# A change to a kernel

A Trainium2 kernel in raw Bass. Each change is traced through the code before it is run; then its result is given, and at the end why.

## The inputs

From the reference program:

~~~python
kernel_name = 'mk_flamingo_gated_d2_seqx_r8_0d72a5'
~~~

The reference program's inputs, by name, type and shape:

~~~text
x: float32 [4, 256, 256]
ctx_1024: float32 [4, 256, 128]
g_xattn: float32 [2]
g_ffn: float32 [2]
L0_xattn_in_proj_w: float32 [256, 128]
L0_xattn_conv_w: float32 [256, 4]
L0_xattn_conv_b: float32 [256]
L0_xattn_x_proj_w: float32 [40, 256]
L0_xattn_dt_proj_w: float32 [256, 8]
L0_xattn_dt_proj_b: float32 [256]
L0_xattn_A_log: float32 [256, 16]
L0_xattn_D: float32 [256]
L0_ffn_w1: float32 [1024, 256]
L0_ffn_w2: float32 [256, 1024]
L1_xattn_Wq: float32 [256, 2048]
L1_xattn_Wk: float32 [128, 2048]
L1_xattn_Wv: float32 [128, 2048]
L1_xattn_Wo: float32 [2048, 256]
L1_xattn_gq: float32 [128]
L1_xattn_gk: float32 [128]
L1_ffn_gate_weight: float32 [8, 256]
L1_ffn_w_gate: float32 [8, 176, 256]
L1_ffn_w_up: float32 [8, 176, 256]
L1_ffn_w_down: float32 [8, 256, 176]
L1_ffn_sw_gate: float32 [352, 256]
L1_ffn_sw_up: float32 [352, 256]
L1_ffn_sw_down: float32 [256, 352]
~~~

## The kernel

This version passes the check below. Parts that the changes do not touch are left out, as marked.

~~~python
from contextlib import ExitStack
import numpy as np
import concourse.bass as bass
from concourse import mybir
F32 = mybir.dt.float32
F32R = mybir.dt.float32r
BF16 = mybir.dt.bfloat16
U32 = mybir.dt.uint32
ALU = mybir.AluOpType
ACT = mybir.ActivationFunctionType
AX = mybir.AxisListType
P = 128
B, S, DM = 4, 256, 256
DC = 128
T = B * S
NT = T // P
DI, NS, TAPS, DR = 256, 16, 4, 8
PAD = 4
CH = P // NS
ST = DI // CH
JT = P // CH
INNER = 1024
FT0 = INNER // P
H = 16
E, F, FS = 8, 176, 352
FALL = E * F + FS
FT = -(-FALL // P)
FTR = E * F // P
EPS = 1e-5
MAGIC = 12582912.0
NSUM_LAG = 3
PIECE_LAG = 2
FIRST_HEAD = 6
PT_LAG, U_LAG = 2, 3
GRP = 4
RING = 3
LEAD = -13.4
END = 16 * B + FIRST_HEAD + U_LAG + 1.2
ORDER = [(0, 0), (1, 0), (0, 1), (1, 1)] + [(ft, c) for ft in range(2, FT) for c in range(2)]
def plan():
    for p in range(16 * B):
        yield p, "piece", p
        yield p + .82, "key_norm", p
        yield p + PIECE_LAG + .42, "piece_T", p
    for n in range(16 * B):
        t = n + FIRST_HEAD
        yield t + .22, "scores", n
        yield t + .22, "head_max", n
        yield t + PT_LAG + .52, "probs_T", n
        yield t + U_LAG + .81, "values", n
        yield t + U_LAG + 1.62, "project_out", n
    for b in range(B):
        t = LEAD if b == 0 else 16 * (b - 1) + 2.6
        yield t, "f_stat", b
        yield t + .5, "f_norm", b
        yield t + 1, "f_quant", b
        yield t + 2, "f_xqT", b
        for a in range(2):
            i, ti = 2 * b + a, t + 3 + 3 * a
            yield ti, "f_up", i
            yield ti + 1.5, "f_peak", i
            yield ti + 2.2, "f_scale", i
            yield ti + 3.2, "f_round", i
            yield ti + 4, "f_hT", i
            yield ti + 5, "f_down", i
        yield t + 11.5, "a_stat", b
        yield t + 12, "a_xn", b
        yield t + 13, "a_lnT", b
        t = 16 * (b + 1) + FIRST_HEAD + U_LAG + .6
        late = .4 if b < B - 1 else 0
        yield t + .3, "m_stat", b
        yield t + .6, "m_xn", b
        yield t + 1, "m_T", b
        yield t + 2, "m_route", b
        yield t + 2.4, "m_pick", b
        yield t + 2.5 + late, "m_weight", b
        yield t + 2.6 + 2 * late, "m_spread", b
        yield t + (4 if b < B - 1 else 3), "m_cwT", b
    for g in range(4):
        yield LEAD + 4.5 + g, "G", g
    yield END - 2, "w_split", 0
    yield END - 1.8, "w_split", 1
    yield END - 1.5, "x_split", 0
    yield END + 1.5, "x_split", 1
    for m, (ft, c) in enumerate(ORDER):
        yield END + m, "gate", m
        yield END + m + .27, "up", m
        yield END + m + .54, "cw", m
        yield END + m + 1.7, "down", m
        if c == 1 and ft + 2 < FT:
            yield END + m + 1.75, "w_split", ft + 2
AFTER = {
    "act": {"piece": .25, "scores": .40, "probs_T": .13, "f_up": .1, "f_stat": 0, "G": .2, "a_lnT": .1, "m_route": .2,
            "x_split": 0, "w_split": 0, "gate": .3, "cw": .4},
    "dve": {"piece": .65, "head_max": .23, "scores": .65, "piece_T": .13, "values": .2, "project_out": .2, "f_xqT": .1,
            "f_hT": .1, "f_down": .2, "a_lnT": .25, "m_T": .1, "m_route": .1, "m_cwT": .1, "x_split": .1, "w_split": .15,
            "up": .3, "cw": .22},
    "pool": {"piece_T": .3, "f_norm": .2, "piece": .40, "scores": .68, "cw": .5, "f_peak": 0, "f_stat": .2, "a_stat": .2, "m_stat": .2},
}
def in_order(engine, mine):
    after = AFTER.get(engine, {})
    for _, name, k in sorted(((t + after.get(name, 0), name, k) for t, name, k in plan() if name in mine), key=lambda e: e[0]):
        mine[name](k)
def build(nc, d):
    with ExitStack() as ctx:
        def sb(name, shape, dt=F32):
            return ctx.enter_context(nc.sbuf_tensor(name, shape, dt))
        def sem(name):
            return ctx.enter_context(nc.semaphore(name))
        ps = ctx.enter_context(nc.psum_tensor("ps", [P, 8, 512], F32))
        x = sb("x", [P, NT, DM])
        ctxn = sb("ctxn", [P, NT, DC])
        ctxH = sb("ctxH", [P, B, PAD + S], F32R)
        ctxL = sb("ctxL", [P, B, PAD + S], F32R)
        inT = sb("inT", [P, DI])
        cstage = sb("cstage", [P, 2048])
        u = sb("u", [P, 2, T])
        xp = sb("xp", [P, 2, 2 * P + DR])
        bcz = sb("bcz", [P, 4096])
        rA = sb("rA", [P, 8192], F32R)
        rK = sb("rK", [P, 4096], F32R)
        sel = sb("sel", [P, 8, P], F32R)
        nwin = sb("nwin", [P, 2 * P - CH])
        work = sb("work", [P, 9216])
        stage = sb("stage", [P, 6144])
        w12q = sb("w12q", [P, 2, 2048], BF16)
        G = sb("G", [P, H, DM])
        xT = sb("xT", [P, 2, 2, 2, S], F32R)
        ident = sb("ident", [P, P])
        identb = sb("identb", [P, P], BF16)
        ones = sb("ones", [P, P])
        small = sb("small", [P, 64])
        acol = sb("acol", [P, ST])
        nacol = sb("nacol", [P, ST])
        dtw = sb("dtw", [DR, DI])
        ec = sb("ec", [P, 2, 3])
        gates = sb("gates", [P, 4])
        tg = sb("tg", [P, 4])
        gqk = sb("gqk", [P, 2])
        gkq = sb("gkq", [P, 1])
        st6 = sb("st6", [P, NT, 6])
        mv = sb("mv", [P, NT, 2])
        ve = sb("ve", [P, NT])
        rstd = sb("rstd", [P, NT])
        nb8 = sb("nb8", [P, NT])
        phalf = sb("phalf", [P, 32])
        nhalf = sb("nhalf", [P, 32])
        q8 = sb("q8", [P, 10, NT])
        wsum = sb("wsum", [P, 2])
        mw = sb("mw", [P, 2])
        iw = sb("iw", [P, 2])
        k2 = sb("k2", [P, 1])
        rr = sb("rr", [P, 4, GRP])
        rv = sb("rv", [P, 4, GRP])
        rq = sb("rq", [P, RING, GRP, 2])
        hs = sb("hs", [P, 4, 8])
        gw = sb("gw", [P, 2, E])
        iota8 = sb("iota8", [P, E])
        cwR = sb("cwR", [P, 2, E], F32R)
        rti = sb("rti", [P, NT, E], U32)
        cwb = cstage[:, 0:TAPS * DI].rearrange("p (j e) -> p j e", j=TAPS)
        wc = cstage[:, 1024:2048].rearrange("p (j e) -> p j e", j=TAPS)
        wcH = rK[:, 0:1024].rearrange("p (j e) -> p j e", j=TAPS)
        wcL = rK[:, 2048:3072].rearrange("p (j e) -> p j e", j=TAPS)
        Bs, Cs = bcz[:, 0:T], bcz[:, T:2 * T]
        sz = bcz[:, 2 * T:4 * T].rearrange("p (i l) -> p i l", i=NT)
        XD = rA[:, 0:4096].rearrange("p (s t) -> p s t", s=4)
        XU = rA[:, 4096:8192].rearrange("p (s t) -> p s t", s=4)
        ctxTr = work[:, 0:T]
        selr = work[:, T:2 * T].rearrange("p (j m) -> p j m", j=8)
        dab = [work[:, 2048:3072], cstage[:, 0:1024]]
        dex = [work[:, 3072:4096], cstage[:, 1024:2048]]
        dlt = [work[:, 4096:5120], stage[:, 4096:5120]]
        dre = [work[:, 5120:6144], stage[:, 5120:6144]]
        dtl = work[0:DR, 8192:9216]
        dA = [work[:, i * T:(i + 1) * T] for i in (0, 1)]
        dBu = [work[:, i * T:(i + 1) * T] for i in (2, 3)]
        hb = [work[:, i * T:(i + 1) * T] for i in (4, 5)]
        hC = [work[:, i * T:(i + 1) * T] for i in (6, 7, 8)]
        wraw = [stage[:, 0:2048], stage[:, 2048:4096]]
        yg = stage[:, 4096:6144].rearrange("p (t n) -> p t n", t=2)
        uf = u[:, :, :].rearrange("p a n -> p (a n)")
        g1 = bcz[:, 0:1024]
        g2 = [bcz[:, 1024:2048], bcz[:, 2048:3072]]
        hq = bcz[:, 3072:3584].bitcast(BF16)
        hT = bcz[:, 3584:4096].bitcast(BF16).rearrange("p (k t) -> p k t", k=FT0)
        xl = uf[:, 0:512].rearrange("p (i c) -> p i c", i=2)
        xq = uf[:, 512:768].bitcast(BF16).rearrange("p (i c) -> p i c", i=2)
        xqT = uf[:, 768:1024].bitcast(BF16).rearrange("p (k t) -> p k t", k=2)
        w1q = w12q[:, 0, :].rearrange("p (k f) -> p k f", k=2)
        w2q = w12q[:, 1, :].rearrange("p (k o) -> p k o", k=FT0)
# ... lines 192 to 202 left out
        PT = [work[:, 5120 + 512 * i:5632 + 512 * i].rearrange("p (k q) -> p k q", k=2) for i in range(3)]
# ... lines 204 to 238 left out
        def _(sp):
            sp.dma_start(inT[:, :], d["inT"]).then_inc(s["ld_wc"], 16)
            sp.dma_start(cstage[:, 0:1024], d["cw"].partition_broadcast(P)).then_inc(s["ld_wc"], 16)
            sp.dma_start(ctxTr, d["ctxT"]).then_inc(s["ld_ctxT"], 16)
            sp.dma_start(ec[:, :, :], d["ec"]).then_inc(s["ld_small"], 16)
# ... lines 244 to 273 left out
        def three(pe, out, pairs):
            terms = [(a, r) for aH, aL, rH, rL in pairs for a, r in ((aH, rH), (aH, rL), (aL, rH))]
            for n, (a, r) in enumerate(terms):
                last = pe.matmul(out, a, r, start=(n == 0), stop=(n == len(terms) - 1))
            return last
        @block.tensor
        def _(pe):
# ... lines 281 to 297 left out
            def xproj(c0, m, bank):
                for hf in range(2):
                    for k in range(2):
                        last = pe.matmul(ps[0:m, bank + hf, :], xp[:, k, c0:c0 + m], u[:, k, 512 * hf:512 * hf + 512],
                                         start=(k == 0), stop=(k == 1))
                last.then_inc(s["xproj_done"], 1)
# ... lines 304 to 315 left out
            def nsum(t):
                et, jj = divmod(t, JT)
                pe.wait_ge(s["hc_done"], t + 1)
                if t == JT:
                    pe.wait_ge(s["yevac"], 1)
                for hf in range(2):
                    last = pe.matmul(ps[:, 6 + hf, :], nwin[:, P - CH - CH * jj:2 * P - CH - CH * jj],
                                     hC[t % 3][:, 512 * hf:512 * hf + 512], start=(jj == 0), stop=(jj == JT - 1))
                last.then_inc(s["nsum_done"], 1)
# ... lines 325 to 356 left out
            def take(bank, sem_, value):
                pe.wait_ge(s[free[bank][0]], free[bank][1])
                free[bank] = (sem_, value)
            def f_xqT(b):
                pe.wait_ge(s["fq"], b + 1)
                take(7, "fqT_evac", b + 1)
                for k in range(2):
                    for i in range(2):
                        last = pe.transpose(ps[:, 7, :].bitcast(BF16)[:, k * S + i * P:k * S + i * P + P],
                                            xq[:, i, k * P:k * P + P], identb[:, :])
                last.then_inc(s["fqT_done"], 1)
            def f_up(i):
                pe.wait_ge(s["fqT_evac"], i // 2 + 1)
                pe.wait_ge(s["wq_done"], 6)
                for n in range(2):
                    take(6 + n, "g1_done", 2 * i + n + 1)
                    for k in range(2):
                        last = pe.matmul(ps[:, 6 + n, :], xqT[:, k, (i % 2) * P:(i % 2) * P + P],
                                         w1q[:, k, 512 * n:512 * n + 512], start=(k == 0), stop=(k == 1))
                    last.then_inc(s["mm1_done"], 1)
            def f_hT(i):
                pe.wait_ge(s["fhq"], i + 1)
                take(7, "fT_evac", i + 1)
                for k in range(FT0):
                    last = pe.transpose(ps[:, 7, :].bitcast(BF16)[:, k * P:k * P + P], hq[:, k * P:k * P + P], identb[:, :])
                last.then_inc(s["fT_done"], 1)
            def f_down(i):
                pe.wait_ge(s["fT_evac"], i + 1)
                take(6, "x2_done", i + 1)
                for k in range(FT0):
                    last = pe.matmul(ps[:, 6, 0:DM], hT[:, k, :], w2q[:, k, :], start=(k == 0), stop=(k == FT0 - 1))
                last.then_inc(s["mm2_done"], 1)
            def value_out(g):
                if g == 0:
                    pe.wait_ge(s["ld_wo"], 16)
                    pe.wait_ge(s["ld_wv"], 16)
                    pe.wait_ge(s["x1_done"], B)
                for n in (2 * g, 2 * g + 1):
                    if n >= 2:
                        pe.wait_ge(s["G_evac"], n - 1)
                    for a in range(2):
                        last = pe.matmul(ps[:, 4 + n % 2, a * DM:(a + 1) * DM], WvT[:, 2 * n + a, :], G[:, 2 * n + a, :],
                                         start=True, stop=True)
                    last.then_inc(s["G_done"], 1)
            def a_lnT(b):
                pe.wait_ge(s["axn"], 2 * b + 2)
                take(7, "axTL", b + 1)
                for k in range(2):
                    for i in range(2):
                        last = pe.transpose(ps[:, 7, k * S + i * P:k * S + i * P + P], xn[:, i, k * P:k * P + P], ident[:, :])
                last.then_inc(s["axT_done"], 1)
            def piece(p):
                b, r = divmod(p, 16)
                g, kind = divmod(r, 4)
                take(6, "raw_done", p + 1)
                if kind < 2:
# ... lines 413 to 416 left out
                    last = three(pe, ps[:, 6, :], [(ctxH[:, b, a_], ctxL[:, b, a_], WkH[:, n_], WkL[:, n_])])
                else:
                    pe.wait_ge(s["axTH"], b + 1)
                    pe.wait_ge(s["axTL"], b + 1)
# ... lines 421 to 427 left out
                last.then_inc(s["piece_done"], 1)
            def piece_T(p):
                G_, kind = divmod(p, 4)
                j = 2 * G_ + kind % 2
                if kind < 2:
# ... lines 433 to 436 left out
                    last.then_inc(s["pT_done"], 1)
                else:
                    pe.wait_ge(s["psq_done"], p + 1)
                    take(7, "qst", j + 1)
                    for a in range(4):
                        last = pe.matmul(ps[:, 7, a:a + 1], psq[kind][:, a * P:a * P + P], ones[:, 0:1], start=True, stop=True)
                    last.then_inc(s["qsum_done"], 1)
            def scores(n):
                G_, a = divmod(n, GRP)
                if a == 0:
                    pe.wait_ge(s["pT_evac"], 2 * G_ + 2)
                    pe.wait_ge(s["raw_done"], 4 * G_ + 4)
                if n >= 2:
                    pe.wait_ge(s["exps"], 2 * (n - 1))
                for qt in range(2):
                    last = pe.matmul(ps[:, n % 2, qt * S:qt * S + S], qT[:, G_ % RING, a, qt * P:qt * P + P],
                                     kT[:, G_ % RING, a, :], start=True, stop=True)
                last.then_inc(s["sc_done"], 1)
            def probs_T(n):
                pe.wait_ge(s["pnorm_done"], n + 1)
                if n >= 2:
                    pe.wait_ge(s["PT_evac"], n - 1)
                for kt in range(2):
                    for qt in range(2):
                        last = pe.transpose(ps[:, 2 + n % 2, kt * S + qt * P:kt * S + qt * P + P],
                                            Pb[n % 4][:, qt, kt * P:kt * P + P], ident[:, :])
                last.then_inc(s["PT_done"], 1)
            def values(n):
                b = n // H
                if n == 0:
                    pe.wait_ge(s["G_evac"], H // 2)
                    pe.wait_ge(s["ld_ctxn"], 48)
                pe.wait_ge(s["PT_evac"], n + 1)
                if n >= 1:
                    pe.wait_ge(s["U_evac"], n)
                for kt in range(2):
                    last = pe.matmul(ps[:, 4, 0:S], ctxn[:, 2 * b + kt, :], PT[n % 3][:, kt, :], start=(kt == 0), stop=(kt == 1))
                last.then_inc(s["U_done"], 1)
            def project_out(n):
                b, h = divmod(n, H)
                pe.wait_ge(s["U_evac"], n + 1)
                if h == 0 and b >= 1:
                    pe.wait_ge(s["x3_done"], b)
                for qt in range(2):
                    last = pe.matmul(ps[:, 5, qt * DM:qt * DM + DM], Us[n % 3][:, qt * P:qt * P + P], G[:, h, :],
                                     start=(h == 0 and qt == 0), stop=(h == H - 1), skip_group_check=True)
                last.then_inc(s["y_done"], 1)
            def m_T(b):
                pe.wait_ge(s["mxn"], 2 * b + 2)
                take(7, "mxT_evac", b + 1)
                for k in range(2):
                    for i in range(2):
                        last = pe.transpose(ps[:, 7, k * S + i * P:k * S + i * P + P], xm[:, i, k * P:k * P + P], ident[:, :])
                last.then_inc(s["mxT_done"], 1)
            def m_route(b):
                pe.wait_ge(s["mxT_evac"], b + 1)
                take(7, "rexp", 2 * b + 2)
                for i in range(2 * b, 2 * b + 2):
                    for k in range(2):
                        last = pe.matmul(ps[:, 7, i * E:i * E + E], xmf[:, k, i * P:i * P + P], gw[:, k, :],
                                         start=(k == 0), stop=(k == 1))
                last.then_inc(s["rl_done"], 1)
            def m_cwT(b):
                pe.wait_ge(s["cw_ready"], b + 1)
                take(7, "cwT_evac", b + 1)
                for i in range(2):
                    last = pe.transpose(ps[0:64, 7, i * P:i * P + P], cwHL[:, i, :], ident[:, :])
                last.then_inc(s["cwT_done"], 1)
            def product(m, which, bank):
                ft, c = ORDER[m]
                rows = min(P, FALL - ft * P)
                t_ = slice(c * 512, c * 512 + 512)
                return three(pe, ps[0:rows, bank, :],
                             [(wH[ft % 2][:, 256 * which + k * P:256 * which + k * P + rows],
                               wL[ft % 2][:, 256 * which + k * P:256 * which + k * P + rows],
                               xmH[:, k, t_], xmL[:, k, t_]) for k in range(2)])
            def gate(m):
                ft, c = ORDER[m]
                if m == 0:
# ... lines 516 to 525 left out
                product(m, 0, 4).then_inc(s["gate_mm"], 1)
            def up(m):
                if m >= 1:
                    pe.wait_ge(s["m1_done"], m)
                product(m, 1, 5).then_inc(s["up_mm"], 1)
            def cw(m):
                ft, c = ORDER[m]
                t_ = slice(c * 512, c * 512 + 512)
                if ft < FTR:
                    pe.wait_ge(s["cwc"], c + 1)
                    if m >= 1:
                        pe.wait_ge(s["m2_done"], m)
                    pe.matmul(ps[:, 6, :], esel[:, ft * P:ft * P + P], cwT[:, t_], start=True, stop=True).then_inc(s["cw_mm"], 1)
            def down(m):
                ft, c = ORDER[m]
                rows = min(P, FALL - ft * P)
# ... lines 542 to 545 left out
                for tt in range(4):
                    i = 4 * c + tt
                    a_ = slice(tt * P, tt * P + P)
                    terms = ((hH[m % 3], wH[ft % 2]), (hH[m % 3], wL[ft % 2]), (hL[m % 3], wH[ft % 2]))
                    for z, (a, w) in enumerate(terms):
                        last = pe.matmul(ps[:, i // 2, (i % 2) * DM:(i % 2) * DM + DM], a[0:rows, a_], w[0:rows, 512:768],
                                         start=(ft == 0 and z == 0 and i % 2 == 0), stop=(ft == FT - 1 and z == 2),
                                         skip_group_check=True)
                last.then_inc(s["down_done"], 1)
            mine = dict(piece=piece, scores=scores, piece_T=piece_T, probs_T=probs_T, project_out=project_out, values=values,
                        f_xqT=f_xqT, f_up=f_up, f_hT=f_hT, f_down=f_down, G=value_out, a_lnT=a_lnT, m_T=m_T, m_route=m_route,
                        m_cwT=m_cwT, gate=gate, up=up, cw=cw, down=down)
            in_order("pe", mine)
        @block.scalar
        def _(act):
# ... lines 561 to 578 left out
            def soft_abs(et):
                act.wait_ge(s["dpre_done"], et + 1)
                act.activation(dab[et], ps[:, 2 + 2 * et:4 + 2 * et, :].rearrange("p a n -> p (a n)"), ACT.Abs,
                               bias=ec[:, et, 1:2]).then_inc(s["dabs"], 1)
            def soft_exp(et):
                act.wait_ge(s["dabs"], et + 1)
                act.activation(dex[et], dab[et], ACT.Exp, scale=-1.0).then_inc(s["dexp"], 1)
            def soft_ln(et):
                act.wait_ge(s["done_1p"], et + 1)
                act.activation(dlt[et], dab[et], ACT.Ln).then_inc(s["dln"], 1)
            def soft_hi(et, half):
                r_ = slice(64 * half, 64 * half + 64)
                act.wait_ge(s["ddelta"], 2 * et + 1)
                act.copy(XD[r_, 2 * et + half, :], dlt[et][r_]).then_inc(s["dhi_done"], 1)
                act.wait_ge(s["ddelta"], 2 * et + 2)
                act.copy(XU[r_, 2 * et + half, :], dab[et][r_]).then_inc(s["dhi_done"], 1)
# ... lines 595 to 606 left out
            for t in range(ST):
# ... lines 608 to 617 left out
                if t in (9, 11):
                    soft_hi(1, (t - 9) // 2)
            def f_up(i):
                act.wait_ge(s["fscale"], i // 2 + 1)
                if i >= 1:
# ... lines 623 to 633 left out
            def value_out(g):
                for n in (2 * g, 2 * g + 1):
                    act.wait_ge(s["G_done"], n + 1)
                    act.copy(G[:, 2 * n:2 * n + 2, :].rearrange("p a n -> p (a n)"), ps[:, 4 + n % 2, :]).then_inc(s["G_evac"], 1)
            def f_stat(b):
                if b == 0:
                    act.wait_ge(s["ld_wq"], 16)
                    act.wait_ge(s["ubc_done"], ST)
                    for n in range(4):
                        k, c = divmod(n, 2)
                        act.copy(WqH[:, k, 1024 * c:1024 * c + 1024], Wqr[:, 1024 * n:1024 * n + 1024]).then_inc(s["wqh"], 1)
            def a_lnT(b):
                act.wait_ge(s["axT_done"], b + 1)
                if b >= 2:
                    act.wait_ge(s["piece_done"], 16 * (b - 1))
                act.copy(xT[:, b % 2, 0, :, :].rearrange("p k t -> p (k t)"), ps[:, 7, :]).then_inc(s["axTH"], 1)
            def piece(p):
                G_, kind = divmod(p, 4)
                act.wait_ge(s["piece_done"], p + 1)
                if kind < 2:
# ... lines 654 to 656 left out
                    act.copy(praw[kind], ps[:, 6, :]).then_inc(s["raw_done"], 1)
                else:
                    if G_ == 0:
                        act.wait_ge(s["wql"], 4)
# ... lines 661 to 665 left out
            def softmax(n):
                act.wait_ge(s["hmax"], 2 * n + 2)
                if n >= 4:
                    act.wait_ge(s["PT_done"], n - 3)
                for qt in range(2):
                    act.activation(Pb[n % 4][:, qt, :], ps[:, n % 2, qt * S:qt * S + S], ACT.Exp,
                                   bias=hs[:, n % 4, 2 + qt:3 + qt], scale=rq[:, (n // GRP) % RING, n % GRP, qt:qt + 1],
                                   accum_out=hs[:, n % 4, 4 + qt:5 + qt]).then_inc(s["exps"], 1)
            def PT_half(n):
                act.wait_ge(s["PT_done"], n + 1)
                if n >= 3:
                    act.wait_ge(s["U_done"], n - 2)
                act.copy(PT[n % 3].rearrange("p k q -> p (k q)"), ps[:, 2 + n % 2, :]).then_inc(s["PT_evac"], 1)
            def m_route(b):
                act.wait_ge(s["rneg"], 2 * b + 2)
                for i in range(2 * b, 2 * b + 2):
                    act.activation(rt[:, i, 0, :], ps[:, 7, i * E:i * E + E], ACT.Exp, bias=rt[:, i, 4, 0:1],
                                   accum_out=rt[:, i, 4, 1:2]).then_inc(s["rexp"], 1)
            def x_split(c):
                act.wait_ge(s["mxT_evac"], 2 * c + 2)
                act.wait_ge(s["piece_done"], 16 * B)
                for k in range(2):
                    act.copy(xmH[:, k, c * 512:c * 512 + 512], xmf[:, k, c * 512:c * 512 + 512]).then_inc(s["xmh"], 1)
            def w_split(ft):
                act.wait_ge(s[f"ld_moe{ft % 4}"], 16 * (ft // 4 + 1))
                act.wait_ge(s["piece_done"], 16 * B)
                if ft >= 2:
                    act.wait_ge(s["down_done"], ORDER.index((ft - 2, 1)) + 1)
                act.copy(wH[ft % 2], wr[ft % 4]).then_inc(s["wsplit"], 1)
            def silu(m):
                rows = min(P, FALL - ORDER[m][0] * P)
                act.wait_ge(s["gate_mm"], m + 1)
                if m == 0:
                    act.wait_ge(s["pT_done"], 8 * B)
                    act.wait_ge(s["psq_done"], 16 * B)
                if m >= 2:
                    act.wait_ge(s["m1_done"], m - 1)
                act.activation(sg[m % 2][0:rows, :], ps[0:rows, 4, :], ACT.Silu).then_inc(s["silu_done"], 1)
            def hidden_hi(m):
                rows = min(P, FALL - ORDER[m][0] * P)
                act.wait_ge(s["m2_done"], m + 1)
                if m >= 3:
                    act.wait_ge(s["down_done"], m - 2)
                act.copy(hH[m % 3][0:rows, :], hm[m % 2][0:rows, :]).then_inc(s["hH_done"], 1)
            mine = dict(piece=piece, scores=softmax, probs_T=PT_half, f_stat=f_stat, f_up=f_up, G=value_out, a_lnT=a_lnT,
                        m_route=m_route, x_split=x_split, w_split=w_split, gate=silu, cw=hidden_hi)
            in_order("act", mine)
        @block.vector
        def _(dve):
            chain = [0]
            def link(ins):
                chain[0] += 1
                ins.then_inc(s["dve_chain"], 1)
                dve.wait_ge(s["dve_chain"], chain[0])
# ... lines 720 to 731 left out
            dve.wait_ge(s["pool_init"], 5)
            def stats(tiles, name, base):
                for i in tiles:
                    dve.bn_stats(st6[:, i, :], x[:, i, :]).then_inc(s[name], 1)
                dve.wait_ge(s[name], base + len(tiles))
                for i in tiles:
                    dve.bn_aggr(mv[:, i, :], st6[:, i, :]).then_inc(s[name], 1)
                dve.wait_ge(s[name], base + 2 * len(tiles))
                a, z = tiles[0], tiles[-1] + 1
                dve.tensor_scalar(ve[:, a:z], mv[:, a:z, 1], EPS, None, ALU.add).then_inc(s[name], 1)
# ... lines 742 to 753 left out
            def ternary(w, part):
                if part == 0:
                    link(dve.tensor_scalar(wraw[w], wraw[w], iw[:, w:w + 1], 1.0, ALU.mult, ALU.min))
                elif part == 1:
                    link(dve.tensor_scalar(wraw[w], wraw[w], -1.0, MAGIC, ALU.max, ALU.add))
                else:
                    dve.tensor_scalar(w12q[:, w, :], wraw[w], MAGIC, None, ALU.subtract).then_inc(s["wq_done"], 1 if w == 0 else 4)
            for part in range(3):
                for w in range(2):
# ... lines 763 to 765 left out
            def soft_relu(et):
                dve.wait_ge(s["dpre_done"], et + 1)
                dve.wait_ge(s["dabs"], et + 1)
                pw = ps[:, 2 + 2 * et:4 + 2 * et, :].rearrange("p a n -> p (a n)")
                dve.tensor_scalar(dre[et], pw, ec[:, et, 1:2], 0.0, ALU.add, ALU.max).then_inc(s["drelu"], 1)
            def soft_1p(et):
                dve.wait_ge(s["dexp"], et + 1)
                dve.tensor_scalar(dab[et], dex[et], 1.0, None, ALU.add).then_inc(s["done_1p"], 1)
                dve.wait_ge(s["done_1p"], et + 1)
                link(dve.scalar_tensor_tensor(dex[et], dab[et], 1.0, dex[et], ALU.subtract, ALU.subtract))
                dve.wait_ge(s["drelu"], et + 1)
                link(dve.tensor_tensor(dex[et], dre[et], dex[et], ALU.subtract))
            def soft_delta(et):
                dve.wait_ge(s["dln"], et + 1)
                dve.tensor_tensor(dlt[et], dlt[et], dex[et], ALU.add).then_inc(s["ddelta"], 1)
                dve.wait_ge(s["ddelta"], 2 * et + 1)
                dve.tensor_tensor(dab[et], dlt[et], u[:, et, :], ALU.mult).then_inc(s["ddelta"], 1)
            def soft_lo(et, half):
                r_ = slice(64 * half, 64 * half + 64)
                o_ = slice(64 - 64 * half, 128 - 64 * half)
                dve.wait_ge(s["dhi_done"], 4 * et + 2 * half + 1)
                dve.tensor_tensor(XD[o_, 2 * et + half, :], dlt[et][r_], XD[r_, 2 * et + half, :].bitcast(F32), ALU.subtract
                                  ).then_inc(s["dlo_done"], 1)
                dve.wait_ge(s["ddelta"], 2 * et + 2)
                dve.wait_ge(s["dhi_done"], 4 * et + 2 * half + 2)
                dve.tensor_tensor(XU[o_, 2 * et + half, :], dab[et][r_], XU[r_, 2 * et + half, :].bitcast(F32), ALU.subtract
                                  ).then_inc(s["dlo_done"], 1)
# ... lines 793 to 798 left out
            def dbu(t):
                dve.wait_ge(s["ubc_done"], t + 1)
                if t >= 2:
                    dve.wait_ge(s["scan_done"], t - 1)
                if t == 0:
                    dve.wait_ge(s["dlo_done"], 4)
                    dve.wait_ge(s["bc_evac"], 1)
                pu = ps[:, 2 + 2 * (t % 2):4 + 2 * (t % 2), :].rearrange("p a n -> p (a n)")
                dve.tensor_tensor(dBu[t % 2], pu, Bs, ALU.mult).then_inc(s["dbu_done"], 1)
            def y_out(et):
                dve.wait_ge(s["nsum_done"], JT * (et + 1))
                py = ps[:, 6:8, :].rearrange("p a n -> p (a n)")
                dve.scalar_tensor_tensor(yg[:, et, :], u[:, et, :], ec[:, et, 2:3], py, ALU.mult, ALU.add).then_inc(s["yevac"], 1)
                dve.wait_ge(s["yevac"], et + 1)
                dve.wait_ge(s["sz_done"], NT)
                ygv = yg[:, et, :].rearrange("p (b l) -> p b l", b=B)
                dve.tensor_tensor(ygv, ygv, sz.rearrange("p (b h) l -> p h b l", h=2)[:, et], ALU.mult).then_inc(s["yg_done"], 1)
# ... lines 816 to 834 left out
            for b in range(B):
                dve.wait_ge(s["yT_done"], B + b + 1)
                x_ = x[:, 2 * b:2 * b + 2, :].rearrange("p i c -> p (i c)")
                dve.scalar_tensor_tensor(x_, ps[:, b, :], tg[:, 0:1], x_, ALU.mult, ALU.add).then_inc(s["x1_done"], 1)
            def f_stat(b):
                z = slice(2 * b, 2 * b + 2)
                dve.wait_ge(s["x1_done"], b + 1)
                stats(range(2 * b, 2 * b + 2), "fst", 5 * b)
            def f_norm(b):
                z = slice(2 * b, 2 * b + 2)
                dve.wait_ge(s["fpow"], 2 * b + 1)
                link(dve.scalar_tensor_tensor(q8[:, 0, z], mv[:, z, 1], float(DM), rstd[:, z], ALU.mult, ALU.mult))
                dve.tensor_tensor(q8[:, 0, z], q8[:, 0, z], rstd[:, z], ALU.mult).then_inc(s["fnorm"], 1)
                for i in range(2):
                    dve.tensor_scalar(xl[:, i, :], x[:, 2 * b + i, :], mv[:, 2 * b + i, 0:1], rstd[:, 2 * b + i:2 * b + i + 1],
                                      ALU.subtract, ALU.mult).then_inc(s["fxl"], 1)
            def row_scales(norm, peak, z, width):
                link(dve.tensor_scalar(norm, norm, 1e-12, None, ALU.max))
                link(dve.reciprocal(norm, norm))
                link(dve.scalar_tensor_tensor(q8[:, 3, z], peak, float(width) ** 0.5, norm, ALU.mult, ALU.mult))
                link(dve.tensor_scalar(q8[:, 3, z], q8[:, 3, z], EPS, None, ALU.max))
                link(dve.reciprocal(q8[:, 4, z], q8[:, 3, z]))
                link(dve.scalar_tensor_tensor(q8[:, 5, z], norm, 127.0 * float(width) ** 0.5, q8[:, 4, z], ALU.mult, ALU.mult))
            def f_quant(b):
                z = slice(2 * b, 2 * b + 2)
                if b == 0:
# ... lines 861 to 870 left out
                if b == 0:
# ... lines 872 to 879 left out
                    link(dve.tensor_scalar(gkq[:, :], gqk[:, 0:1], gqk[:, 1:2], float(P) ** -0.5, ALU.mult, ALU.mult))
            def f_xqT(b):
                dve.wait_ge(s["fqT_done"], b + 1)
                dve.tensor_copy(xqT.rearrange("p k t -> p (k t)"), ps[:, 7, :].bitcast(BF16)[:, 0:512]).then_inc(s["fqT_evac"], 1)
            def f_peak(i):
                dve.wait_ge(s["fact"], 2 * i + 1)
                link(dve.tensor_reduce(q8[:, 2, i:i + 1], g2[i % 2], AX.X, ALU.max, apply_absolute_value=True))
            def f_scale(i):
                i_ = slice(i, i + 1)
                dve.wait_ge(s["fpow2"], i + 1)
                row_scales(q8[:, 8, i_], q8[:, 2, i_], i_, INNER)
                link(dve.tensor_tensor(q8[:, 9, i_], q8[:, 3, i_], k2[:, :], ALU.mult))
            def f_round(i):
                i_ = slice(i, i + 1)
                dve.wait_ge(s["fact"], 2 * i + 2)
                link(dve.tensor_scalar(g2[i % 2], g2[i % 2], q8[:, 5, i_], MAGIC, ALU.mult, ALU.add))
                dve.tensor_scalar(hq, g2[i % 2], MAGIC, None, ALU.subtract).then_inc(s["fhq"], 1)
            def f_hT(i):
                dve.wait_ge(s["fT_done"], i + 1)
                dve.tensor_copy(hT.rearrange("p k t -> p (k t)"), ps[:, 7, :].bitcast(BF16)).then_inc(s["fT_evac"], 1)
            def f_down(i):
                dve.wait_ge(s["mm2_done"], i + 1)
                dve.scalar_tensor_tensor(x[:, i, :], ps[:, 6, 0:DM], q8[:, 9, i:i + 1], x[:, i, :], ALU.mult, ALU.add
                                         ).then_inc(s["x2_done"], 1)
            def a_ln(b):
                dve.wait_ge(s["x2_done"], 2 * b + 2)
                stats(range(2 * b, 2 * b + 2), "aln", 5 * b)
            def a_xn(b):
                dve.wait_ge(s["apow"], b + 1)
                for i in range(2):
                    dve.tensor_scalar(xn[:, i, :], x[:, 2 * b + i, :], mv[:, 2 * b + i, 0:1], rstd[:, 2 * b + i:2 * b + i + 1],
                                      ALU.subtract, ALU.mult).then_inc(s["axn"], 1)
            def a_lnT(b):
                dve.wait_ge(s["axTH"], b + 1)
                dve.tensor_tensor(xT[:, b % 2, 1, :, :].rearrange("p k t -> p (k t)"), ps[:, 7, :],
                                  xT[:, b % 2, 0, :, :].rearrange("p k t -> p (k t)").bitcast(F32), ALU.subtract
                                  ).then_inc(s["axTL"], 1)
            def piece_stats(p):
                G_, kind = divmod(p, 4)
                if kind >= 2:
                    return
                j = 2 * G_ + kind
                dve.wait_ge(s["psq_done"], p + 1)
                if G_ >= 1:
                    dve.wait_ge(s["kpow"], j - 1)
                dve.tensor_reduce(rr[:, kind, :], psq[kind].rearrange("p (a c) -> p a c", a=GRP), AX.X, ALU.add
                                  ).then_inc(s["kst"], 1)
                dve.wait_ge(s["kst"], 2 * j + 1)
                dve.tensor_scalar(rr[:, kind, :], rr[:, kind, :], 1.0 / P, EPS, ALU.mult, ALU.add).then_inc(s["kst"], 1)
            def piece_evac(p):
                G_, kind = divmod(p, 4)
                j = 2 * G_ + kind % 2
                if kind < 2:
# ... lines 933 to 938 left out
                    dve.tensor_scalar(kT[:, G_ % RING, :, kind * P:kind * P + P], ps[:, 7, :].rearrange("p (a t) -> p a t", a=GRP),
                                      gkq[:, 0:1], None, ALU.mult).then_inc(s["pT_evac"], 1)
                else:
                    dve.wait_ge(s["qsum_done"], j + 1)
                    if G_ >= 1:
                        dve.wait_ge(s["qpow"], j - 1)
                    dve.tensor_scalar(rr[:, kind, :], ps[:, 7, 0:4], 1.0 / P, EPS, ALU.mult, ALU.add).then_inc(s["qst"], 1)
            def head_max(n):
                dve.wait_ge(s["sc_done"], n + 1)
                if n >= 4:
                    dve.wait_ge(s["pnorm_done"], n - 3)
                dve.tensor_reduce(hs[:, n % 4, 0:2], ps[:, n % 2, :].rearrange("p (a k) -> p a k", a=2), AX.X, ALU.max
                                  ).then_inc(s["hmax"], 1)
                dve.wait_ge(s["hmax"], 2 * n + 1)
                if n % GRP == 0:
                    dve.wait_ge(s["qpow"], 2 * (n // GRP) + 2)
                dve.scalar_tensor_tensor(hs[:, n % 4, 2:4], hs[:, n % 4, 0:2], -1.0, rq[:, (n // GRP) % RING, n % GRP, :],
                                         ALU.mult, ALU.mult).then_inc(s["hmax"], 1)
            def head_recip(n):
                dve.wait_ge(s["exps"], 2 * n + 2)
                dve.reciprocal(hs[:, n % 4, 6:8], hs[:, n % 4, 4:6]).then_inc(s["hrec"], 1)
            def U_out(n):
                dve.wait_ge(s["U_done"], n + 1)
                if n >= 3:
                    dve.wait_ge(s["y_done"], n - 2)
                dve.tensor_copy(Us[n % 3], ps[:, 4, 0:S]).then_inc(s["U_evac"], 1)
            def x3(b):
                dve.wait_ge(s["y_done"], H * (b + 1))
                x_ = x[:, 2 * b:2 * b + 2, :].rearrange("p i c -> p (i c)")
                dve.scalar_tensor_tensor(x_, ps[:, 5, :], tg[:, 2:3], x_, ALU.mult, ALU.add).then_inc(s["x3_done"], 1)
            def y_ready(n):
                if n % H == H - 1:
                    x3(n // H)
            def m_ln(b):
                dve.wait_ge(s["x3_done"], b + 1)
                stats(range(2 * b, 2 * b + 2), "mln", 5 * b)
            def m_xn(b):
                dve.wait_ge(s["mpow"], b + 1)
                for i in range(2):
                    dve.tensor_scalar(xm[:, i, :], x[:, 2 * b + i, :], mv[:, 2 * b + i, 0:1], rstd[:, 2 * b + i:2 * b + i + 1],
                                      ALU.subtract, ALU.mult).then_inc(s["mxn"], 1)
            def m_T(b):
                dve.wait_ge(s["mxT_done"], b + 1)
                dve.tensor_copy(xmf[:, :, b * S:b * S + S], ps[:, 7, :].rearrange("p (k t) -> p k t", k=2)).then_inc(s["mxT_evac"], 1)
            def m_route(b):
                z = slice(2 * b, 2 * b + 2)
                dve.wait_ge(s["rl_done"], b + 1)
                for i in range(2 * b, 2 * b + 2):
                    dve.tensor_reduce(rt[:, i, 4, 0:1], ps[:, 7, i * E:i * E + E], AX.X, ALU.max, negate=True).then_inc(s["rneg"], 1)
            def m_pick(b):
                z = slice(2 * b, 2 * b + 2)
                dve.wait_ge(s["rexp"], 2 * b + 2)
                link(dve.reciprocal(rt[:, z, 4, 2:3], rt[:, z, 4, 1:2]))
                link(dve.tensor_tensor(rt[:, z, 0, :], rt[:, z, 0, :], rt[:, z, 4, 2:3].to_broadcast([P, 2, E]), ALU.mult))
                for i in range(2 * b, 2 * b + 2):
                    link(dve.max(rt[:, i, 1, :], rt[:, i, 0, :]))
                for i in range(2 * b, 2 * b + 2):
                    link(dve.max_index(rti[:, i, :], rt[:, i, 1, :], rt[:, i, 0, :]))
            def m_weight(b):
                z = slice(2 * b, 2 * b + 2)
                link(dve.tensor_copy(rt[:, z, 2, :], rti[:, z, :]))
                link(dve.tensor_tensor(rt[:, z, 4, 3:4], rt[:, z, 1, 0:1], rt[:, z, 1, 1:2], ALU.add))
                link(dve.tensor_scalar(rt[:, z, 4, 3:4], rt[:, z, 4, 3:4], 1e-20, None, ALU.add))
                link(dve.reciprocal(rt[:, z, 4, 4:5], rt[:, z, 4, 3:4]))
                link(dve.tensor_tensor(rt[:, z, 3, 0:2], rt[:, z, 1, 0:2], rt[:, z, 4, 4:5].to_broadcast([P, 2, 2]), ALU.mult))
            def m_spread(b):
                z = slice(2 * b, 2 * b + 2)
                for i in range(2 * b, 2 * b + 2):
# ... lines 1007 to 1014 left out
                dve.tensor_tensor(cwHL[:, :, 32:32 + E], rt[:, z, 5, :], cwR[:, :, :].bitcast(F32), ALU.subtract
                                  ).then_inc(s["cw_ready"], 1)
            def m_cwT(b):
                dve.wait_ge(s["cwT_done"], b + 1)
                dve.tensor_copy(cwTf[:, b * S:b * S + S], ps[0:64, 7, 0:S]).then_inc(s["cwT_evac"], 1)
                if b == 1:
                    dve.wait_ge(s["cwT_evac"], 2)
                if b == B - 1:
                    dve.wait_ge(s["cwT_evac"], B)
                    dve.tensor_copy(cwT[:, 512:1024], cwTf[:, 512:1024]).then_inc(s["cwc"], 1)
            def x_split(c):
                for k in range(2):
                    dve.wait_ge(s["xmh"], 2 * c + k + 1)
                    dve.tensor_tensor(xmL[:, k, c * 512:c * 512 + 512], xmf[:, k, c * 512:c * 512 + 512],
                                      xmH[:, k, c * 512:c * 512 + 512].bitcast(F32), ALU.subtract).then_inc(s["xml"], 1)
                if c == 0:
                    dve.wait_ge(s["piece_done"], 16 * B)
                    dve.tensor_copy(cwT[:, 0:512], cwTf[:, 0:512]).then_inc(s["cwc"], 1)
            def w_split(ft):
                dve.wait_ge(s["wsplit"], ft + 1)
                dve.tensor_tensor(wL[ft % 2], wr[ft % 4], wH[ft % 2].bitcast(F32), ALU.subtract).then_inc(s["wsplitL"], 1)
            def gated(m):
                rows = min(P, FALL - ORDER[m][0] * P)
                dve.wait_ge(s["silu_done"], m + 1)
                dve.wait_ge(s["up_mm"], m + 1)
                if m >= 2:
                    dve.wait_ge(s["hL_done"], m - 1)
                    dve.wait_ge(s["hH_done"], m - 1)
                ins = dve.tensor_tensor(hm[m % 2][0:rows, :], ps[0:rows, 5, :], sg[m % 2][0:rows, :], ALU.mult)
                ins.then_inc(s["m1_done"], 1)
            def weighted(m):
                ft, c = ORDER[m]
                rows = min(P, FALL - ft * P)
                hm_ = hm[m % 2][0:rows, :]
                dve.wait_ge(s["m1_done"], m + 1)
                if ft < FTR:
                    dve.wait_ge(s["cw_mm"], m + 1)
                    dve.tensor_tensor(hm_, ps[0:rows, 6, :], hm_, ALU.mult).then_inc(s["m2_done"], 1)
                else:
                    dve.tensor_copy(small[:, 1:2], tg[:, 0:1]).then_inc(s["m2_done"], 1)
            mine = dict(piece=piece_stats, head_max=head_max, scores=head_recip, piece_T=piece_evac, values=U_out,
                        project_out=y_ready, f_stat=f_stat, f_norm=f_norm, f_quant=f_quant, f_xqT=f_xqT, f_peak=f_peak,
                        f_scale=f_scale, f_round=f_round, f_hT=f_hT, f_down=f_down, a_stat=a_ln, a_xn=a_xn, a_lnT=a_lnT,
                        m_stat=m_ln, m_xn=m_xn, m_T=m_T, m_route=m_route, m_pick=m_pick, m_weight=m_weight, m_spread=m_spread, m_cwT=m_cwT, x_split=x_split,
                        w_split=w_split, up=gated, cw=weighted)
            in_order("dve", mine)
            dve.wait_ge(s["down_done"], 2 * FT)
# ... lines 1062 to 1066 left out
        def _(pool):
# ... lines 1068 to 1086 left out
            pool.wait_ge(s["sz_done"], NT)
            def f_stat(b):
                z = slice(2 * b, 2 * b + 2)
                pool.wait_ge(s["fst"], 5 * b + 5)
                pool.tensor_tensor(rstd[:, z], ve[:, z], nhalf[:, 0:2], ALU.pow).then_inc(s["fpow"], 1)
            def f_norm2(b):
                z = slice(2 * b, 2 * b + 2)
                pool.wait_ge(s["fnorm"], b + 1)
                pool.tensor_tensor(q8[:, 1, z], q8[:, 0, z], phalf[:, 0:2], ALU.pow).then_inc(s["fpow"], 1)
            def f_chain(i):
                pool.wait_ge(s["fact"], 2 * i + 2)
                pool.tensor_tensor(q8[:, 8, i:i + 1], q8[:, 7, i:i + 1], phalf[:, 0:1], ALU.pow).then_inc(s["fpow2"], 1)
            def a_ln(b):
                pool.wait_ge(s["aln"], 5 * b + 5)
                pool.tensor_tensor(rstd[:, 2 * b:2 * b + 2], ve[:, 2 * b:2 * b + 2], nhalf[:, 0:2], ALU.pow).then_inc(s["apow"], 1)
            def m_ln(b):
                if b == 0:
                    pool.memset(cwHL, 0.0).then_inc(s["cwz"], 1)
                pool.wait_ge(s["mln"], 5 * b + 5)
                pool.tensor_tensor(rstd[:, 2 * b:2 * b + 2], ve[:, 2 * b:2 * b + 2], nhalf[:, 0:2], ALU.pow).then_inc(s["mpow"], 1)
            def square(p):
# ... lines 1108 to 1110 left out
                if kind < 2:
                    if G_ >= 1:
                        pool.wait_ge(s["kst"], 2 * (j - 2) + 1)
                    src = praw[kind]
                else:
                    if G_ >= 1:
                        pool.wait_ge(s["qsum_done"], j - 1)
                    a = 2 * (kind - 2)
                    src = qT[:, G_ % RING, a:a + 2, :].rearrange("p a t -> p (a t)")
                pool.tensor_tensor(psq[kind], src, src, ALU.mult).then_inc(s["psq_done"], 1)
            def key_norm(p):
                G_, kind = divmod(p, 4)
                if kind < 2:
                    j = 2 * G_ + kind
                    pool.wait_ge(s["kst"], 2 * j + 2)
                    pool.tensor_tensor(rv[:, kind, :], rr[:, kind, :], nhalf[:, 0:GRP], ALU.pow).then_inc(s["kpow"], 1)
                    pool.wait_ge(s["kpow"], j + 1)
                    pr = praw[kind].rearrange("p (a c) -> p a c", a=GRP)
                    pool.tensor_tensor(pr, pr, rv[:, kind, :].unsqueeze(2).to_broadcast([P, GRP, P]), ALU.mult
                                       ).then_inc(s["pnorm"], 1)
            def query_norm(p):
                G_, kind = divmod(p, 4)
                if kind >= 2:
                    j = 2 * G_ + kind - 2
                    pool.wait_ge(s["qst"], j + 1)
                    if G_ >= RING:
                        pool.wait_ge(s["exps"], 2 * GRP * (G_ - RING + 1))
                    a = 2 * (kind - 2)
                    pool.tensor_tensor(rq[:, G_ % RING, a:a + 2, :].rearrange("p a q -> p (a q)"), rr[:, kind, :], nhalf[:, 0:GRP],
                                       ALU.pow).then_inc(s["qpow"], 1)
            def normalise(n):
                pool.wait_ge(s["hrec"], n + 1)
                pool.tensor_tensor(Pb[n % 4], Pb[n % 4], hs[:, n % 4, 6:8].unsqueeze(2).to_broadcast([P, 2, S]), ALU.mult
                                   ).then_inc(s["pnorm_done"], 1)
            def w_split(ft):
                if ft == 0:
                    pool.wait_ge(s["piece_done"], 16 * B)
                    pool.dma_start(esel, d["esel"]).then_inc(s["ld_esel"], 16)
            def expert(m):
                rows = min(P, FALL - ORDER[m][0] * P)
                pool.wait_ge(s["hH_done"], m + 1)
                pool.tensor_tensor(hL[m % 3][0:rows, :], hm[m % 2][0:rows, :], hH[m % 3][0:rows, :].bitcast(F32), ALU.subtract
                                   ).then_inc(s["hL_done"], 1)
            mine = dict(piece=square, key_norm=key_norm, piece_T=query_norm, scores=normalise, f_stat=f_stat, f_norm=f_norm2, f_peak=f_chain,
                        a_stat=a_ln, m_stat=m_ln, w_split=w_split, cw=expert)
            in_order("pool", mine)
def kernel(**inputs):
    import concourse.bacc as bacc
    from concourse.bass_utils import run_bass_kernel_spmd
    a = {k: np.asarray(v) for k, v in inputs.items()}
    c = np.ascontiguousarray
    def rows(w, n):
        return w.reshape(n, P, -1).transpose(1, 0, 2)
    p, m = np.arange(P)[:, None], np.arange(P)[None, :]
    sel = np.stack([(p % 64 == 8 * j + m // NS) for j in range(8)], 1).astype(np.float32)
# ... lines 1166 to 1169 left out
    esel = ((r % 32 == f // F) & (r % 32 < E)).astype(np.float32)
    gate = np.concatenate([a["L1_ffn_w_gate"].reshape(E * F, DM), a["L1_ffn_sw_gate"]])
    up = np.concatenate([a["L1_ffn_w_up"].reshape(E * F, DM), a["L1_ffn_sw_up"]])
    dn = np.concatenate([a["L1_ffn_w_down"].transpose(0, 2, 1).reshape(E * F, DM), a["L1_ffn_sw_down"].T])
    moe = np.zeros((FT, P, 768), np.float32)
    for i in range(FT):
        n = min(P, FALL - i * P)
        s_ = slice(i * P, i * P + n)
        for k in range(2):
            moe[i, :, k * P:k * P + n] = gate[s_, k * P:k * P + P].T
            moe[i, :, 256 + k * P:256 + k * P + n] = up[s_, k * P:k * P + P].T
        moe[i, :n, 512:768] = dn[s_]
    xpw = a["L0_xattn_x_proj_w"]
# ... lines 1183 to 1185 left out
    arrays = {
        "x": a["x"], "ctx": a["ctx_1024"],
        "ctxT": c(a["ctx_1024"].reshape(T, DC).T),
        "inT": c(a["L0_xattn_in_proj_w"].T),
        "cw": c(a["L0_xattn_conv_w"].T.reshape(-1)),
        "ec": c(np.stack([a["L0_xattn_conv_b"], a["L0_xattn_dt_proj_b"], a["L0_xattn_D"]], 1).reshape(2, P, 3).transpose(1, 0, 2)),
        "gates": c(np.array([a["g_xattn"][0], a["g_ffn"][0], a["g_xattn"][1], a["g_ffn"][1]])),
# ... lines 1193 to 1199 left out
        "gw": c(rows(a["L1_ffn_gate_weight"].T, 2)), "iota8": np.tile(np.arange(E, dtype=np.float32), (P, 1)),
# ... lines 1201 to 1203 left out
    d = {n: nc.dram_tensor("in_" + n, v.shape, mybir.dt.from_np(v.dtype), kind="ExternalInput").ap() for n, v in arrays.items()}
    d["out"] = nc.dram_tensor("out", (B, S, DM), F32, kind="ExternalOutput").ap()
    build(nc, d)
    r_ = run_bass_kernel_spmd(nc, [{"in_" + n: v for n, v in arrays.items()}], core_ids=[0])
    return r_.results[0]["out"]
~~~

## The check

Each version is built for the chip and then run in the instruction-level simulator with its race detector on. The run must end, and the outputs must be finite and agree with the reference within bounds. A version can fail by a data race, a semaphore race, a deadlock, NaN or inf, wrong values, a read of memory that it has not written, or a refusal by the build. The simulator fills memory that was never written with NaN and refuses most reads of bytes that still belong to an earlier tile.

## Change 1, to the kernel above

~~~diff
--- before.py
+++ after.py
@@ -29,66 +29,44 @@
 EPS = 1e-5
 MAGIC = 12582912.0
 NSUM_LAG = 3
-PIECE_LAG = 2
-FIRST_HEAD = 6
-PT_LAG, U_LAG = 2, 3
 GRP = 4
 RING = 3
-LEAD = -13.4
-END = 16 * B + FIRST_HEAD + U_LAG + 1.2
 ORDER = [(0, 0), (1, 0), (0, 1), (1, 1)] + [(ft, c) for ft in range(2, FT) for c in range(2)]
+AT = {
+    "piece": 0, "piece_T": 2.42, "key_norm": .82,
+    "scores": 6.22, "head_max": 6.22, "probs_T": 8.52, "values": 9.81, "project_out": 10.62,
+    "f_stat": 2.6, "f_norm": 3.1, "f_quant": 3.6, "f_xqT": 4.6, "f_up": 5.6, "f_peak": 7.1, "f_scale": 7.8, "f_round": 8.8,
+    "f_hT": 9.6, "f_down": 10.6, "second": 3, "a_stat": 14.1, "a_xn": 14.6, "a_lnT": 15.6,
+    "m_stat": 10.9, "m_xn": 11.2, "m_T": 11.6, "m_route": 12.6, "m_pick": 13, "m_weight": 13.5, "m_spread": 14, "m_cwT": 14.6,
+    "gate": 0, "up": .27, "cw": .54, "down": 1.7, "w_split": 1.75,
+}
+LEAD = -16.0
+END = 16 * B + 10.2
 def plan():
-    for p in range(16 * B):
-        yield p, "piece", p
-        yield p + .82, "key_norm", p
-        yield p + PIECE_LAG + .42, "piece_T", p
-    for n in range(16 * B):
-        t = n + FIRST_HEAD
-        yield t + .22, "scores", n
-        yield t + .22, "head_max", n
-        yield t + PT_LAG + .52, "probs_T", n
-        yield t + U_LAG + .81, "values", n
-        yield t + U_LAG + 1.62, "project_out", n
+    def at(base, k, *names):
+        return [(base + AT[name], name, k) for name in names]
+    for k in range(16 * B):
+        yield from at(k, k, "piece", "piece_T", "key_norm", "scores", "head_max", "probs_T", "values", "project_out")
     for b in range(B):
-        t = LEAD if b == 0 else 16 * (b - 1) + 2.6
-        yield t, "f_stat", b
-        yield t + .5, "f_norm", b
-        yield t + 1, "f_quant", b
-        yield t + 2, "f_xqT", b
+        t = LEAD if b == 0 else 16 * (b - 1)
+        yield from at(t, b, "f_stat", "f_norm", "f_quant", "f_xqT", "a_stat", "a_xn", "a_lnT")
         for a in range(2):
-            i, ti = 2 * b + a, t + 3 + 3 * a
-            yield ti, "f_up", i
-            yield ti + 1.5, "f_peak", i
-            yield ti + 2.2, "f_scale", i
-            yield ti + 3.2, "f_round", i
-            yield ti + 4, "f_hT", i
-            yield ti + 5, "f_down", i
-        yield t + 11.5, "a_stat", b
-        yield t + 12, "a_xn", b
-        yield t + 13, "a_lnT", b
-        t = 16 * (b + 1) + FIRST_HEAD + U_LAG + .6
-        late = .4 if b < B - 1 else 0
-        yield t + .3, "m_stat", b
-        yield t + .6, "m_xn", b
-        yield t + 1, "m_T", b
-        yield t + 2, "m_route", b
-        yield t + 2.4, "m_pick", b
-        yield t + 2.5 + late, "m_weight", b
-        yield t + 2.6 + 2 * late, "m_spread", b
-        yield t + (4 if b < B - 1 else 3), "m_cwT", b
+            yield from at(t + AT["second"] * a, 2 * b + a, "f_up", "f_peak", "f_scale", "f_round", "f_hT", "f_down")
+        t = 16 * b + 15
+        if b < B - 1:
+            yield from at(t, b, "m_stat", "m_xn", "m_T", "m_route", "m_pick", "m_weight", "m_spread", "m_cwT")
+    for k, name in enumerate(("m_stat", "m_xn", "m_T", "m_route", "m_pick", "m_weight", "m_spread", "m_cwT")):
+        yield END + (.5, .8, 1.4, 2.4, 2.7, 2.8, 2.9, 3.4)[k], name, B - 1
     for g in range(4):
-        yield LEAD + 4.5 + g, "G", g
+        yield LEAD + 7.1 + g, "G", g
     yield END - 2, "w_split", 0
     yield END - 1.8, "w_split", 1
     yield END - 1.5, "x_split", 0
     yield END + 1.5, "x_split", 1
     for m, (ft, c) in enumerate(ORDER):
-        yield END + m, "gate", m
-        yield END + m + .27, "up", m
-        yield END + m + .54, "cw", m
-        yield END + m + 1.7, "down", m
+        yield from at(END + m, m, "gate", "up", "cw", "down")
         if c == 1 and ft + 2 < FT:
-            yield END + m + 1.75, "w_split", ft + 2
+            yield from at(END + m, ft + 2, "w_split")
 AFTER = {
     "act": {"piece": .25, "scores": .40, "probs_T": .13, "f_up": .1, "f_stat": 0, "G": .2, "a_lnT": .1, "m_route": .2,
             "x_split": 0, "w_split": 0, "gate": .3, "cw": .4},
~~~

### Trace

1. Hunks, in order.
   - Constants: `PIECE_LAG`, `FIRST_HEAD`, `PT_LAG` and `U_LAG` go. `LEAD` becomes -16.0, `END` becomes `16 * B + 10.2`, and a table `AT` of offsets is added.
   - Loops over p and n: merged into one loop on k through `at`. Touches PSUM banks 0-7 through the order of pieces and heads.
   - Loop over b, first half: f_* and a_* now use `t = LEAD` or `16 * (b - 1)` plus `AT`.
   - Loop over b, m_* part: b < 3 uses `16 * b + 15` plus `AT`; b = 3 gets its own tuple relative to `END`. Touches bank 7, `mxT_evac`, `cw_ready`, `cwT_evac`, `cwc`.
   - `G` keeps a literal offset, now `LEAD + 7.1 + g`; gate/up/cw/down and the `w_split` for `ft + 2`: rewritten through `AT`.
   - No buffer, shape, access pattern or wait changes. Only the sort keys used by `in_order` can change, and so the program order on each engine.

2. Head pipeline. The old keys were scores n + 6 + .22, probs_T n + 6 + 2.52, values n + 6 + 3.81, project_out n + 6 + 4.62. The new keys are n + 6.22, 8.52, 9.81, 10.62. piece is 0, key_norm .82 and piece_T 2 + .42 = 2.42. For k = 0, 31 and 63 the values agree apart from rounding. `in_order` sorts with `key=lambda e: e[0]`, so only near-equal keys on one engine could swap. On PE the fractions are .0, .42, .22, .52, .81, .62, with no ties among these.

3. FFN and attention norm. Old b = 0: f_stat at -13.4. New: -16 + 2.6 = -13.4. Old b = 1: 2.6, 3.1, 3.6, 4.6, first f_up 5.6, f_peak 7.1, f_scale 7.8, f_round 8.8, f_hT 9.6, f_down 10.6, a_stat 14.1, a_xn 14.6, a_lnT 15.6. `AT` has the same numbers, and `"second": 3` matches `3 * a`. G: -13.4 + 4.5 = -8.9 against -16 + 7.1 = -8.9. Equal.

4. m_* for b < 3. Old t = 16(b+1) + 9.6 = 16b + 25.6 with late = .4. This gives m_stat 25.9, m_xn 26.2, m_T 26.6, m_route 27.6, m_pick 28.0, m_weight 28.5, m_spread 29.0, m_cwT 29.6 (each plus 16b). New: 15 + 10.9 = 25.9, then 26.2, 26.6, 27.6, 28, 28.5, 29, 29.6. Equal.

5. Can ties flip harmfully through rounding or yield order? On PE, m_T(b) at 16b + 26.6 meets the first f_down of batch b+2 at 16(b+1) + 10.6, and m_cwT(b) at 29.6 meets the second f_down at 29.6.
   - m_T and m_cwT use `take(7, ...)` while f_down uses `take(6, "x2_done", i + 1)`, so the two do not share a bank claim.
   - m_T waits for `mxn` from the vector engine at about 26.2, f_down for `fT_evac` at about 25.7. For the second pair `cw_ready` comes at 29.0 and `fT_evac` at 28.7. Each producer sits earlier in vector order, so either order proceeds.
   - On pool, m_stat at 26.1 meets the second f_peak at 16 + 10.1 = 26.1. Their waits, `mln` (vector, 25.9) and `fact` (scalar, about 24.7), do not need each other.
   These ties close.

6. m_* for b = 3. END = 74.2 both times. Old t = 73.6 with late = 0: m_stat 73.9, m_xn 74.2, m_T 74.6, m_route 75.6, m_pick 76.0, m_weight 76.1, m_spread 76.2, m_cwT t + 3 = 76.6. New, END plus the tuple: 74.7, 75.0, 75.6, 76.6, 76.9, 77.0, 77.1, 77.6. This group really moves, by .8 to 1.0, into the expert phase.

7. x_split(1) against the later m_T(3). Scalar: `act.wait_ge(s["mxT_evac"], 2 * c + 2)` waits for 4 at key END + 1.5 = 75.7. PE m_T(3) is at 75.6, vector m_T at 75.6 + .1 = 75.7, vector x_split(1) at 75.7 + .1 = 75.8. The evacuation precedes the split on the vector queue, and PE's m_T precedes gate(2) at 76.2. Bank 7 is untouched by gate (4), up (5), cw (6) and down (banks 0-3). This closes.

8. Does cw for the second half still come after m_cwT(3) on PE? ORDER is (0,0), (1,0), (0,1), (1,1), ... so m = 2 is ft = 0, c = 1. cw(2) runs
   `if ft < FTR:` with FTR = 8·176 // 128 = 11, so it executes `pe.wait_ge(s["cwc"], c + 1)`, that is `cwc` >= 2.
   The increments of `cwc` in view are one in vector `x_split` under `if c == 0`, and one in vector `m_cwT` under `if b == B - 1`. The value is 1 until m_cwT(3) has run on the vector engine.
   That begins with `dve.wait_ge(s["cwT_done"], b + 1)`, here 4, and PE raises `cwT_done` only at the end of PE's m_cwT(3).

9. PE keys near there (`AFTER` has no "pe" entry): m_T(3) 75.6, down(0) 75.9, gate(2) 76.2, up(2) 76.47, m_route(3) 76.6, cw(2) 74.2 + 2 + .54 = 76.74, down(1) 76.9, gate(3) 77.2, up(3) 77.47, m_cwT(3) 77.6. cw(2) comes before m_cwT(3). In the old order m_cwT(3) at 76.6 came before 76.74. PE now waits in cw(2) for `cwc` = 2, whose second increment needs a transpose placed later in PE's own instruction stream. The wait cannot be met.

10. The vector side has a second loop. weighted(2) has key 76.74 + .22 = 76.96 and does `dve.wait_ge(s["cw_mm"], m + 1)`, that is 3. m_weight(3) at 77.0 and m_spread(3) at 77.1 follow it. m_spread raises `cw_ready`, which PE's m_cwT(3) needs. So even PE's transpose alone would lack its input while the vector engine waits for cw(2).

11. Could PE fail to reach cw(2), or fail earlier? cw(2)'s other wait, `m2_done` >= 2, is met by weighted(1) at 75.74 + .22 = 75.96, which is before m_pick. The aliases of `xm`, `cwHL`, `sg` and `hm` stand in left-out lines, as do parts of gate, down and m_spread, so a race caused by the later m_xn(3) cannot be ruled in or out. Nothing printed shows one.

12. Weighing: every other group keeps its order, with harmless ties. The last batch's routing moved past cw(2), and two wait cycles follow on every schedule: PE on itself through `cwc`, and PE with the vector engine through `cw_mm` and `cw_ready`. The forecast is a run that stops in the expert phase with PE and the vector engine waiting; an unseen alias race is only a possibility.

Verdict before the run: it deadlocks (chance of passing: 2 in 100).

### Result

The version deadlocked.

~~~text
DeadlockException: Deadlock detected!
simulate(): machine quiescent with 30 timeline(s) still parked — deadlock:
  core 0 I-3047: parked on SemWait { wait: SyncWait { sync_type: semaphore, id: 220, ant_name: Some("cwc"), wait_mode: sem_ge_imm, wait_value: Some(2), wait_reg: None }, receive_overhead_ns: 12 }
  core 0 I-4885: parked on SemWait { wait: SyncWait { sync_type: semaphore, id: 230, ant_name: Some("m2_done"), wait_mode: sem_ge_imm, wait_value: Some(3), wait_reg: None }, receive_overhead_ns: 8 }
  core 0 I-7097: parked on SemWait { wait: SyncWait { sync_type: semaphore, id: 227, ant_name: Some("cw_mm"), wait_mode: sem_ge_imm, wait_value: Some(3), wait_reg: None }, receive_overhead_ns: 7 }
[cut]
~~~

## Trying a fix

Steps 9 and 10 found it: `cwc` 2 is PE's wait in cw(2), `cw_mm` 3 the vector engine's in weighted(2), `m2_done` 3 the scalar engine's in hidden_hi(2); the rest is cut. The tuple for batch `B - 1` must place m_cwT(3) before cw(2).

~~~diff
--- before.py
+++ after.py
@@ -57,5 +57,5 @@
             yield from at(t, b, "m_stat", "m_xn", "m_T", "m_route", "m_pick", "m_weight", "m_spread", "m_cwT")
     for k, name in enumerate(("m_stat", "m_xn", "m_T", "m_route", "m_pick", "m_weight", "m_spread", "m_cwT")):
-        yield END + (.5, .8, 1.4, 2.4, 2.7, 2.8, 2.9, 3.4)[k], name, B - 1
+        yield END + (-.3, 0, .4, 1.4, 1.8, 1.9, 2.0, 2.4)[k], name, B - 1
     for g in range(4):
         yield LEAD + 7.1 + g, "G", g
~~~

PE's m_cwT(3) moves to 76.6, before cw(2) at 76.74. On the vector engine m_spread(3) is at 76.2 and m_cwT at 76.7, before gated(2) at 76.77, so `cwc` reaches 2. The vector engine's m_stat at 73.9 still follows x3(3) at 73.82. These are the passing kernel's keys up to rounding, and no near tie appears in this group. A late race or bad value that the deadlock hid is the small remaining risk. Chance of passing: 95 in 100.

The patched version passed the check.

The pass confirms that the last batch's keys caused the stop; the patched version was not run on a chip. It cures the fault. The table `AT` stays, and all eight offsets return to their old places up to rounding; the later routing of the last batch is given up. The run did not test whether the first four offsets had to move too; `m_pick` had to, because `m_weight` reads the `rti` that it writes and must stand after it. No other printed place needs mending.

## Why change 1 failed

The rule comes from the code: each engine's stream waits in program order, so an increment that a wait needs must not stand behind that wait in the same stream, nor behind a wait on another engine that closes a cycle with it.

Before the change the keys protected these lines: PE's `m_cwT` stood at 76.6 and the vector engine's `m_spread` at 76.2, each ahead of the wait concerned. A chip would hang too; the Trainium skill names unsatisfiable semaphore waits as a cause of hangs.

The trace in hindsight. The forecast of the trace was right, and steps 8 and 9 decided it by the right cause. Step 10's wait on `cw_mm` is in the message; the printed wait on `m2_done` was not predicted but follows from it. Step 11 left an alias race open because of left-out lines. The deadlock came first, so the failing run could not settle what would happen in the code after it. The patched version passed the race detector, but with m_xn(3) back at 74.2 it does not test the later place. The second cycle, step 10, is absent from the patched version, where `m_spread` at 76.2 precedes `weighted(2)` at 76.96.

To carry over. When a change rewrites the sort keys that order each engine's instructions, recompute the keys of any group whose offsets were not copied exactly, and check that no semaphore's producer now stands behind the wait that needs it, in the same stream or through a cycle of waits with other engines.
